# A change to a kernel

A Trainium2 kernel in raw Bass. Each change is traced through the code before it is run; then its result is given, and at the end why.

## The inputs

From the reference program:

~~~python
kernel_name = 'mk_cond_seq_d1_seqx_r4_389f8b'
_drawn_inputs = setup_inputs
def setup_inputs(seed: int=0):
    np.random.seed(seed)
    _w = jnp.asarray
    def _rec_inputs():
        import jax
        import jax.numpy as jnp
        _rk = jax.random.key(seed)
        x = -0.0003929 + 0.9999 * jax.random.normal(jax.random.fold_in(_rk, 1), (32, 256, 256), jnp.float32)
        _lenS = 256 - jax.random.randint(jax.random.fold_in(_rk, 7), (32,), 0, max(1, 256 // 4) + 1, jnp.int32)
        _lenS2 = 256 - jax.random.randint(jax.random.fold_in(_rk, 8), (32,), 0, max(1, 256 // 4) + 1, jnp.int32)
        cond_256 = -0.0209273 + 1.04763 * jax.random.normal(jax.random.fold_in(_rk, 11), (32, 64), jnp.float32)
        return (x, cond_256)
    x, cond_256 = _rec_inputs()
    def _L0_cond_setup():
        import jax, jax.numpy as jnp
        import numpy as np
        EPS = 1e-06
        def act_quant(x):
            scale = 127.0 / jnp.clip(jnp.max(jnp.abs(x), axis=-1, keepdims=True), 1e-05, None)
            return jnp.clip(jnp.round(x * scale), -128.0, 127.0) / scale
        def weight_quant(w):
            scale = 1.0 / jnp.clip(jnp.mean(jnp.abs(w)), 1e-05, None)
            return jnp.clip(jnp.round(w * scale), -1.0, 1.0) / scale
        key = jax.random.key(seed)
        k0, k1, k2, k3, k4 = jax.random.split(key, 5)
        B, S, D, FF, C = (4, 1024, 256, 1024, 64)
        return {'x': jax.random.normal(k0, (B, S, D), jnp.float32), 'cond': jax.random.normal(k1, (B, C), jnp.float32), 'norm_w': jax.random.normal(k2, (D, C), jnp.float32) * 0.02, 'up_w': jax.random.normal(k3, (2 * FF, D), jnp.float32) * 0.02, 'down_w': jax.random.normal(k4, (D, FF), jnp.float32) * 0.02}
    _L0_cond_all = _L0_cond_setup()
    _L0_cond_in = {k: v for k, v in _L0_cond_all.items() if k in ('norm_w', 'up_w', 'down_w')}
    del _L0_cond_all
    return {'x': x, 'cond_256': cond_256, 'L0_cond_norm_w': _L0_cond_in['norm_w'], 'L0_cond_up_w': _L0_cond_in['up_w'], 'L0_cond_down_w': _L0_cond_in['down_w']}
def setup_inputs(seed=0):
    import zlib
    import numpy as np
    out = dict(_drawn_inputs(seed))
    spreads = {}
    factors = {'cond_256': 8.0, 'L0_cond_norm_w': 8.0}
    for name, (base, spread) in spreads.items():
        noise = np.random.default_rng([zlib.crc32(name.encode()), seed]).standard_normal(out[name].shape)
        drawn = base * np.exp(spread * noise) if base else spread * noise
        out[name] = jnp.asarray(drawn.astype(out[name].dtype))
    for name, factor in factors.items():
        out[name] = (out[name] * factor).astype(out[name].dtype)
    return out
~~~

## The kernel

This version passes the check below.

~~~python
from contextlib import ExitStack
import concourse.bass as bass
from concourse import mybir
P = 128
def build(nc, x, x_t, cond_t, norm_w_t, up_w_t, down_w_t, out):
    fp32, fp32r, bf16, i16 = mybir.dt.float32, mybir.dt.float32r, mybir.dt.bfloat16, mybir.dt.int16
    ALU, ACT, AX = mybir.AluOpType, mybir.ActivationFunctionType, mybir.AxisListType
    B, _, _, D = x.shape
    D = x.shape[3]
    TPB = x.shape[2]
    C = cond_t.shape[0]
    KD = D // P
    NP = up_w_t.shape[0]
    W = up_w_t.shape[4]
    FF = NP * W
    KF = FF // P
    TILES = B * TPB
    UNIT = 4
    UNITS = TILES // UNIT
    RMS_EPS = 1e-6
    CLIP = 1e-5
    ROUND = 1.5 * 2.0 ** 23
    LAG = 3
    ctx = ExitStack()
    with ctx:
        def sb(name, shape, dt):
            return ctx.enter_context(nc.sbuf_tensor(name, shape, dt))
        def ps(name, shape, dt):
            return ctx.enter_context(nc.psum_tensor(name, shape, dt))
        def sem(name):
            return ctx.enter_context(nc.semaphore(name))
        up_raw = sb("up_raw", [P, NP * 2, KD, W], fp32)
        up_hi = sb("up_hi", [P, NP * 2, KD, W], fp32r)
        up_lo = sb("up_lo", [P, NP * 2, KD, W], fp32r)
        down_raw = sb("down_raw", [P, KF, D], fp32)
        down_tmp = sb("down_tmp", [P, KF, D], fp32)
        down_t = sb("down_t", [P, KF, D], bf16)
        cond_sb = sb("cond_sb", [C, B], fp32)
        norm_sb = sb("norm_sb", [C, D], fp32)
        scale_t = sb("scale_t", [P, KD, B], fp32)
        ones = sb("ones", [P, P], fp32)
        minus_half = sb("minus_half", [P, 1], fp32)
        rms_eps = sb("rms_eps", [P, 1], fp32)
        abs_sum = sb("abs_sum", [P, 1], fp32)
        mean_abs = sb("mean_abs", [P, 1], fp32)
        down_scale = sb("down_scale", [P, 1], fp32)
        x_all = sb("x_all", [P, B, TPB, D], fp32)
        xt_in = [sb(f"xt_in{i}", [P, KD, TPB, P], fp32) for i in range(2)]
        scaled = [sb(f"scaled{i}", [P, KD, P], fp32) for i in range(2)]
        a_hi = [sb(f"a_hi{i}", [P, KD, P], fp32r) for i in range(2)]
        a_lo = [sb(f"a_lo{i}", [P, KD, P], fp32r) for i in range(2)]
        squares = [sb(f"squares{i}", [P, D], fp32) for i in range(2)]
        mean_sq = sb("mean_sq", [P, UNIT], fp32)
        mean_sq_eps = sb("mean_sq_eps", [P, UNIT], fp32)
        rstd = sb("rstd", [P, UNIT], fp32)
        gelu = [sb(f"gelu{i}", [P, W], fp32) for i in range(NP)]
        h = [sb(f"h{i}", [P, FF], fp32) for i in range(2)]
        h_max = sb("h_max", [P, UNIT], fp32)
        q_step = sb("q_step", [P, UNIT], fp32)
        q_scale = sb("q_scale", [P, UNIT], fp32)
        y_scale = sb("y_scale", [P, UNIT], fp32)
        q_rounded = [sb(f"q_rounded{i}", [P, FF], fp32) for i in range(2)]
        q = [sb(f"q{i}", [P, FF], bf16) for i in range(2)]
        q_t = [sb(f"q_t{i}", [P, KF, P], bf16) for i in range(UNIT)]
        y_sb = [sb(f"y_sb{i}", [P, TPB, D], fp32) for i in range(2)]
        p_gate = [ps(f"p_gate{i}", [P, W], fp32) for i in range(NP)]
        p_val = [ps(f"p_val{i}", [P, W], fp32) for i in range(NP)]
        p_y = [ps(f"p_y{i}", [P, 512], fp32) for i in range(2)]
        up_in = [sem(f"up_in{i}") for i in range(NP * 2 * KD)]
        down_in = sem("down_in")
        cond_in = sem("cond_in")
        norm_in = sem("norm_in")
        xt_landed = [sem(f"xt_landed{i}") for i in range(2)]
        x_landed = [sem(f"x_landed{i}") for i in range(2)]
        stored = [sem(f"stored{i}") for i in range(2)]
        consts_ready = sem("consts_ready")
        pool_step = sem("pool_step")
        dve_step = sem("dve_step")
        scale_done = sem("scale_done")
        scale_ready = sem("scale_ready")
        up_hi_ready = sem("up_hi_ready")
        up_lo_ready = sem("up_lo_ready")
        abs_ready = sem("abs_ready")
        total_done = sem("total_done")
        ternary_step = sem("ternary_step")
        down_ready = sem("down_ready")
        y_scale_ready = sem("y_scale_ready")
        a_ready = sem("a_ready")
        squares_done = sem("squares_done")
        rstd_ready = sem("rstd_ready")
        gate_done = sem("gate_done")
        val_done = sem("val_done")
        gelu_done = sem("gelu_done")
        h_done = sem("h_done")
        q_rounded_ready = sem("q_rounded_ready")
        q_ready = sem("q_ready")
        qt_landed = [sem(f"qt_landed{i}") for i in range(UNIT)]
        y_done = sem("y_done")
        y_ready = sem("y_ready")
        def units(eng, body, last=None):
            body(0, True)
            with eng.Fori(1, UNITS) as u:
                body(u, False)
        block = ctx.enter_context(nc.Block())
        @block.sync
        def _(sp):
            def load_xt(u, i):
                sp.dma_start(xt_in[i][:, :, :, :], x_t[bass.ds(2 * u + i, 1)]).then_inc(xt_landed[i], 16)
            def load_x(u, i):
                b = 2 * u + i
                sp.dma_start(x_all[:, bass.ds(b, 1), :, :],
                             x[bass.ds(b, 1)].rearrange("b p j d -> p b j d")).then_inc(x_landed[i], 16)
            def store(u, i):
                b = 2 * u + i
                sp.wait_ge(y_ready, UNIT * u + TPB * i + TPB)
                sp.dma_start(out[bass.ds(b, 1)].rearrange("b p j d -> p b j d"),
                             y_sb[i][:, :, :].rearrange("p (b j) d -> p b j d", b=1)).then_inc(stored[i], 16)
            tiles = sp.alloc_register("tiles")
            def transpose(u, j):
                count = UNIT * u + j + 1
                if not isinstance(u, int):
                    sp.reg_mov(tiles, count)
                    count = tiles
                sp.wait_ge(q_ready, 1)
                sp.wait_ge(q_ready, count)
                sp.dma_start_transpose(q_t[j][:, :, :], q[j % 2][:, :]).then_inc(qt_landed[j], 16)
            def load_up(c):
                for k in range(KD):
                    sp.dma_start(up_raw[:, c, k, :], up_w_t[c // 2, c % 2, :, k, :]).then_inc(up_in[c * KD + k], 16)
            load_xt(0, 0)
            load_up(0)
            load_up(1)
            load_x(0, 0)
            load_up(2)
            load_up(3)
            sp.dma_start(down_raw[:, :, :], down_w_t).then_inc(down_in, 16)
            load_xt(0, 1)
            load_x(0, 1)
            def unit(u, first, last):
                for j in range(UNIT):
                    i = j // TPB
                    if j >= 1:
                        transpose(u, j - 1)
                    elif not first:
                        transpose(u - 1, UNIT - 1)
                    if j % TPB == 0 and not first:
                        store(u - 1, i)
                    if j % TPB == TPB - 1 and not last:
                        sp.wait_ge(a_ready, UNIT * u + TPB * (i + 1))
                        sp.wait_ge(squares_done, UNIT * u + TPB * (i + 1))
                        load_xt(u + 1, i)
                        load_x(u + 1, i)
            unit(0, True, False)
            with sp.Fori(1, UNITS - 1) as u:
                unit(u, False, False)
            unit(UNITS - 1, False, True)
            transpose(UNITS - 1, UNIT - 1)
            for i in range(2):
                store(UNITS - 1, i)
            for i in range(2):
                sp.wait_ge(stored[i], 16 * (UNITS + 1))
        @block.gpsimd
        def _(pool):
            pool.memset(ones[:, :], 1.0).then_inc(consts_ready, 1)
            pool.memset(minus_half[:, :], -0.5).then_inc(pool_step, 1)
            pool.memset(rms_eps[:, :], RMS_EPS).then_inc(pool_step, 1)
            pool.wait_ge(pool_step, 2)
            pool.wait_ge(scale_ready, 1)
            BEFORE, PER_TILE = 2, 3
            def tile(u, j, first):
                i, half, s = j // TPB, j % TPB, j % 2
                t = UNIT * u + j
                step = BEFORE + PER_TILE * t
                b = 2 * u + i
                if half == 0:
                    pool.wait_ge(xt_landed[i], 16 * (u + 1))
                if not (first and j < 2):
                    pool.wait_ge(val_done, NP * (t - 1))
                scale = scale_t[:, :, bass.ds(b, 1)].to_broadcast([P, KD, P])
                def mean():
                    pool.wait_ge(squares_done, t + 1)
                    pool.tensor_tensor(mean_sq_eps[:, j:j + 1], mean_sq[:, j:j + 1], rms_eps[:, :],
                                       ALU.add).then_inc(pool_step, 1)
                def product():
                    pool.tensor_tensor(scaled[s][:, :, :], xt_in[i][:, :, half, :], scale,
                                       ALU.mult).then_inc(pool_step, 1)
                    pool.tensor_tensor(a_hi[s][:, :, :], xt_in[i][:, :, half, :], scale,
                                       ALU.mult).then_inc(pool_step, 1)
                def low_part():
                    pool.tensor_tensor(a_lo[s][:, :, :], scaled[s][:, :, :], a_hi[s][:, :, :].bitcast(fp32),
                                       ALU.subtract).then_inc(a_ready, 1)
                if first:
                    product()
                    pool.wait_ge(pool_step, step + 2)
                    low_part()
                    mean()
                    pool.wait_ge(pool_step, step + 3)
                else:
                    mean()
                    product()
                    pool.wait_ge(pool_step, step + 3)
                    low_part()
                pool.tensor_tensor(rstd[:, j:j + 1], mean_sq_eps[:, j:j + 1], minus_half[:, :],
                                   ALU.pow).then_inc(rstd_ready, 1)
            def unit(u, first):
                for j in range(UNIT):
                    tile(u, j, first)
            units(pool, unit)
        @block.scalar
        def _(act):
            def square(u, j, first=False):
                if not (first and j < 2):
                    act.wait_ge(squares_done, UNIT * u + j - 1)
                i = j // TPB
                if j % TPB == 0:
                    act.wait_ge(x_landed[i], 16 * (u + 1))
                b = 2 * u + i
                act.activation(squares[j % 2][:, :], x_all[:, bass.ds(b, 1), j % TPB, :].rearrange("p b d -> p (b d)"), ACT.Square,
                               scale=D ** -0.5, accum_out=mean_sq[:, j:j + 1]).then_inc(squares_done, 1)
            def integers(u, j, first):
                t = UNIT * u + j
                act.wait_ge(q_rounded_ready, t + 1)
                if not (first and j < 2):
                    before = (u, j - 2) if j >= 2 else (u - 1, j - 2 + UNIT)
                    act.wait_ge(qt_landed[before[1]], 16 * (before[0] + 1))
                act.activation(q[j % 2][:, :], q_rounded[j % 2][:, :], ACT.Copy, bias=-ROUND).then_inc(q_ready, 1)
            act.preload_act_table(ACT.Gelu)
            act.dma_start(cond_sb[:, :], cond_t).then_inc(cond_in, 16)
            act.dma_start(norm_sb[:, :], norm_w_t).then_inc(norm_in, 16)
            for c in range(NP * 2):
                for k in range(KD):
                    act.wait_ge(up_in[c * KD + k], 16)
                    act.activation(up_hi[:, c, k, :], up_raw[:, c, k, :], ACT.Copy).then_inc(up_hi_ready, 1)
                if c == 1:
                    square(0, 0, True)
            square(0, 1, True)
            def unit(u, first, last=False):
                for j in range(UNIT):
                    t = UNIT * u + j
                    act.wait_ge(rstd_ready, t + 1)
                    for c in range(NP):
                        act.wait_ge(gate_done, NP * t + c + 1)
                        if not (first and j == 0):
                            act.wait_ge(h_done, NP * (t - 1) + c + 1)
                        act.activation(gelu[c][:, :], p_gate[c][:, :], ACT.Gelu,
                                       scale=rstd[:, j:j + 1]).then_inc(gelu_done, 1)
                        if c == 0 and j >= 1:
                            integers(u, j - 1, first)
                        elif c == 0 and not first:
                            integers(u - 1, UNIT - 1, False)
                    if first and j == 0:
                        act.wait_ge(down_in, 16)
                        act.activation(down_tmp[:, :, :], down_raw[:, :, :], ACT.Abs,
                                       accum_out=abs_sum[:, :]).then_inc(abs_ready, 1)
                    if j + 2 < UNIT:
                        square(u, j + 2)
                    elif not last:
                        square(u + 1, j + 2 - UNIT)
            unit(0, True)
            with act.Fori(1, UNITS - 1) as u:
                unit(u, False)
            unit(UNITS - 1, False, last=True)
            integers(UNITS - 1, UNIT - 1, False)
        @block.vector
        def _(dve):
            for i in range(2):
                dve.sem_inc(stored[i], 16)
            dve.wait_ge(scale_done, 1)
            nc.vector.tensor_scalar(scale_t[:, :, :], p_y[0][:, 0:KD * B].rearrange("p (k b) -> p k b", k=KD),
                                    1.0, None, ALU.add).then_inc(scale_ready, 1)
            for c in range(NP * 2 * KD):
                dve.wait_ge(up_hi_ready, c + 1)
                cols = (slice(None), c // KD, c % KD, slice(None))
                nc.vector.tensor_tensor(up_lo[cols], up_raw[cols], up_hi[cols].bitcast(fp32),
                                        ALU.subtract).then_inc(up_lo_ready, 1)
            def ternary():
                dve.wait_ge(total_done, 1)
                nc.vector.tensor_scalar(mean_abs[:, :], p_y[1][:, 0:1], 1.0 / (FF * D), CLIP,
                                        ALU.mult, ALU.max).then_inc(ternary_step, 1)
                dve.wait_ge(ternary_step, 1)
                nc.vector.reciprocal(down_scale[:, :], mean_abs[:, :]).then_inc(ternary_step, 1)
                dve.wait_ge(ternary_step, 2)
                nc.vector.tensor_scalar(down_tmp[:, :, :], down_raw[:, :, :], down_scale[:, 0:1], ROUND,
                                        ALU.mult, ALU.add).then_inc(ternary_step, 1)
                dve.wait_ge(ternary_step, 3)
                nc.vector.tensor_scalar(down_tmp[:, :, :], down_tmp[:, :, :], ROUND, 1.0,
                                        ALU.subtract, ALU.min).then_inc(ternary_step, 1)
                dve.wait_ge(ternary_step, 4)
                nc.vector.tensor_scalar(down_t[:, :, :], down_tmp[:, :, :], -1.0, None,
                                        ALU.max).then_inc(down_ready, 1)
            PER_TILE = 3
            def finish(u, j):
                i, half = j // TPB, j % TPB
                t = UNIT * u + j
                dve.wait_ge(y_done, t + 1)
                dve.wait_ge(y_scale_ready, t + 1)
                if half == 0:
                    dve.wait_ge(stored[i], 16 * (u + 1))
                nc.vector.scalar_tensor_tensor(y_sb[i][:, half, :], p_y[j % 2][:, 0:D], y_scale[:, j:j + 1],
                                               x_all[:, bass.ds(2 * u + i, 1), half, :].rearrange("p b d -> p (b d)"),
                                               op0=ALU.mult, op1=ALU.add).then_inc(y_ready, 1)
            def unit(u, first):
                for j in range(UNIT):
                    t, s = UNIT * u + j, j % 2
                    step = PER_TILE * t
                    dve.wait_ge(rstd_ready, t + 1)
                    for c in range(NP):
                        dve.wait_ge(val_done, NP * t + c + 1)
                        dve.wait_ge(gelu_done, NP * t + c + 1)
                        nc.vector.scalar_tensor_tensor(h[s][:, c * W:(c + 1) * W], p_val[c][:, :],
                                                       rstd[:, j:j + 1], gelu[c][:, :],
                                                       op0=ALU.mult, op1=ALU.mult).then_inc(h_done, 1)
                        if c == 0:
                            if j >= LAG:
                                finish(u, j - LAG)
                            elif not first:
                                finish(u - 1, j - LAG + UNIT)
                    dve.wait_ge(h_done, NP * (t + 1))
                    nc.vector.tensor_reduce(h_max[:, j:j + 1], h[s][:, :], axis=AX.X, op=ALU.max,
                                            apply_absolute_value=True).then_inc(dve_step, 1)
                    dve.wait_ge(dve_step, step + 1)
                    nc.vector.tensor_scalar(q_step[:, j:j + 1], h_max[:, j:j + 1], CLIP, 1.0 / 127.0,
                                            ALU.max, ALU.mult).then_inc(dve_step, 1)
                    dve.wait_ge(dve_step, step + 2)
                    nc.vector.reciprocal(q_scale[:, j:j + 1], q_step[:, j:j + 1]).then_inc(dve_step, 1)
                    if not (first and j < 2):
                        dve.wait_ge(q_ready, t - 1)
                    dve.wait_ge(dve_step, step + 3)
                    nc.vector.tensor_scalar(q_rounded[s][:, :], h[s][:, :], q_scale[:, j:j + 1], ROUND,
                                            ALU.mult, ALU.add).then_inc(q_rounded_ready, 1)
                    if first and j == 0:
                        ternary()
                    nc.vector.tensor_scalar(y_scale[:, j:j + 1], q_step[:, j:j + 1], mean_abs[:, 0:1], None,
                                            ALU.mult).then_inc(y_scale_ready, 1)
            unit(0, True)
            with dve.Fori(1, UNITS) as u:
                unit(u, False)
            for j in range(UNIT - LAG, UNIT):
                finish(UNITS - 1, j)
        @block.tensor
        def _(pe):
            pe.wait_ge(cond_in, 16)
            pe.wait_ge(norm_in, 16)
            for k in range(KD):
                last = nc.tensor.matmul(p_y[0][:, k * B:(k + 1) * B], norm_sb[:, k * P:(k + 1) * P], cond_sb[:, :],
                                        start=True, stop=True)
            last.then_inc(scale_done, 1)
            def up(u, j, c, first):
                s = j % 2
                t = UNIT * u + j
                if c == 0:
                    pe.wait_ge(a_ready, t + 1)
                for which, bank, done, read in ((0, p_gate[c], gate_done, gelu_done), (1, p_val[c], val_done, h_done)):
                    col = 2 * c + which
                    if not (first and j == 0):
                        pe.wait_ge(read, NP * (t - 1) + c + 1)
                    products = [(a_lo[s], up_hi, up_hi_ready), (a_hi[s], up_lo, up_lo_ready), (a_hi[s], up_hi, None)]
                    for n, (a, w, part) in enumerate(products):
                        for k in range(KD):
                            if first and j == 0 and part is not None:
                                pe.wait_ge(part, col * KD + k + 1)
                            last = nc.tensor.matmul(bank[:, :], a[:, k, :], w[:, col, k, :],
                                                    start=(n == 0 and k == 0),
                                                    stop=(n == len(products) - 1 and k == KD - 1))
                    last.then_inc(done, 1)
            def down(u, j, first):
                t = UNIT * u + j
                pe.wait_ge(qt_landed[j], 16 * (u + 1))
                if not (first and j < 2):
                    pe.wait_ge(y_ready, t - 1)
                elif j == 0:
                    pe.wait_ge(down_ready, 1)
                for k in range(KF):
                    last = nc.tensor.matmul(p_y[j % 2][:, 0:D], q_t[j][:, k, :], down_t[:, k, :],
                                            start=(k == 0), stop=(k == KF - 1))
                last.then_inc(y_done, 1)
            def unit(u, first):
                for j in range(UNIT):
                    up(u, j, 0, first)
                    if j >= LAG:
                        down(u, j - LAG, first)
                    elif not first:
                        down(u - 1, j - LAG + UNIT, False)
                    if first and j == 1:
                        pe.wait_ge(consts_ready, 1)
                        pe.wait_ge(abs_ready, 1)
                        nc.tensor.matmul(p_y[1][:, 0:1], ones[:, :], abs_sum[:, :], start=True,
                                         stop=True).then_inc(total_done, 1)
                    up(u, j, 1, first)
            unit(0, True)
            with pe.Fori(1, UNITS) as u:
                unit(u, False)
            for j in range(UNIT - LAG, UNIT):
                down(UNITS - 1, j, False)
def kernel(x, cond_256, L0_cond_norm_w, L0_cond_up_w, L0_cond_down_w):
    import numpy as np
    import concourse.bacc as bacc
    from concourse.bass_utils import run_bass_kernel_spmd
    B, S, D = x.shape
    KD, TPB = D // P, S // P
    FF = L0_cond_down_w.shape[1]
    W = 512
    tokens = np.ascontiguousarray(x).reshape(B, P, TPB, D)
    laid = {
        "x": tokens,
        "x_t": np.ascontiguousarray(tokens.reshape(B, P, TPB, KD, P).transpose(0, 4, 3, 2, 1)),
        "cond_t": np.ascontiguousarray(np.asarray(cond_256).T),
        "norm_w_t": np.ascontiguousarray(np.asarray(L0_cond_norm_w).T),
        "up_w_t": np.ascontiguousarray(
            np.asarray(L0_cond_up_w).reshape(2, FF // W, W, KD, P)[::-1].transpose(1, 0, 4, 3, 2)),
        "down_w_t": np.ascontiguousarray(np.asarray(L0_cond_down_w).reshape(D, FF // P, P).transpose(2, 1, 0)),
    }
    nc = bacc.Bacc("TRN2", target_bir_lowering=False, num_devices=1)
    args = [nc.dram_tensor(name, a.shape, mybir.dt.from_np(a.dtype), kind="ExternalInput").ap()
            for name, a in laid.items()]
    out = nc.dram_tensor("out", (B, P, TPB, D), mybir.dt.float32, kind="ExternalOutput").ap()
    build(nc, *args, out)
    r = run_bass_kernel_spmd(nc, [laid], core_ids=[0])
    return r.results[0]["out"].reshape(B, S, D)
~~~

## The check

Each version is built for the chip and then run in the instruction-level simulator with its race detector on. The run must end, and the outputs must be finite and agree with the reference within bounds. A version can fail by a data race, a semaphore race, a deadlock, NaN or inf, wrong values, a read of memory that it has not written, or a refusal by the build. The simulator fills memory that was never written with NaN and refuses most reads of bytes that still belong to an earlier tile. The race detector takes semaphore waits and drains, with what follows from them, as order. Queue order serves between TensorE's matmuls and transposes, except in the row-tile case below; on another engine it does not order a compute instruction's write after an earlier compute instruction's read, whatever the distance. It also counts as data races, when nothing orders them, two engines on one PSUM bank and 32-partition quadrant, reads included; two matmuls from different row tiles of one tiling mode into one bank and quadrant; and two Pool instructions in which different Q7 cores both read or both write the same 16 partitions, the cores being counted from each operand's start partition. A wait on an engine's compute instruction covers its earlier compute instructions. Most reads of SBUF or PSUM bytes last written under another tensor's name are refused, padding included.

## Change 1, to the kernel above

~~~diff
--- before.py
+++ after.py
@@ -20,6 +20,7 @@
     RMS_EPS = 1e-6
     CLIP = 1e-5
     ROUND = 1.5 * 2.0 ** 23
+    WARM = (6, 8)
     LAG = 3
     ctx = ExitStack()
     with ctx:
@@ -61,7 +62,7 @@
         y_scale = sb("y_scale", [P, UNIT], fp32)
         q_rounded = [sb(f"q_rounded{i}", [P, FF], fp32) for i in range(2)]
         q = [sb(f"q{i}", [P, FF], bf16) for i in range(2)]
-        q_t = [sb(f"q_t{i}", [P, KF, P], bf16) for i in range(UNIT)]
+        q_t = [sb(f"q_t{i}", [P, KF, P], bf16) for i in range(2 * UNIT)]
         y_sb = [sb(f"y_sb{i}", [P, TPB, D], fp32) for i in range(2)]
         p_gate = [ps(f"p_gate{i}", [P, W], fp32) for i in range(NP)]
         p_val = [ps(f"p_val{i}", [P, W], fp32) for i in range(NP)]
@@ -86,6 +87,7 @@
         down_ready = sem("down_ready")
         y_scale_ready = sem("y_scale_ready")
         a_ready = sem("a_ready")
+        a_hi_ready = sem("a_hi_ready")
         squares_done = sem("squares_done")
         rstd_ready = sem("rstd_ready")
         gate_done = sem("gate_done")
@@ -94,9 +96,11 @@
         h_done = sem("h_done")
         q_rounded_ready = sem("q_rounded_ready")
         q_ready = sem("q_ready")
-        qt_landed = [sem(f"qt_landed{i}") for i in range(UNIT)]
+        qt_landed = [sem(f"qt_landed{i}") for i in range(2 * UNIT)]
         y_done = sem("y_done")
         y_ready = sem("y_ready")
+        def slot(u, j):
+            return (j + UNIT, 1) if isinstance(u, int) and u == UNITS - 1 else (j, u + 1)
         def units(eng, body, last=None):
             body(0, True)
             with eng.Fori(1, UNITS) as u:
@@ -123,15 +127,18 @@
                     count = tiles
                 sp.wait_ge(q_ready, 1)
                 sp.wait_ge(q_ready, count)
-                sp.dma_start_transpose(q_t[j][:, :, :], q[j % 2][:, :]).then_inc(qt_landed[j], 16)
+                n, _ = slot(u, j)
+                sp.dma_start_transpose(q_t[n][:, :, :], q[j % 2][:, :]).then_inc(qt_landed[n], 16)
             def load_up(c):
                 for k in range(KD):
                     sp.dma_start(up_raw[:, c, k, :], up_w_t[c // 2, c % 2, :, k, :]).then_inc(up_in[c * KD + k], 16)
+            sp.dma_start(cond_sb[:, :], cond_t).then_inc(cond_in, 16)
+            sp.dma_start(norm_sb[:, :], norm_w_t).then_inc(norm_in, 16)
             load_xt(0, 0)
             load_up(0)
             load_up(1)
+            load_up(2)
             load_x(0, 0)
-            load_up(2)
             load_up(3)
             sp.dma_start(down_raw[:, :, :], down_w_t).then_inc(down_in, 16)
             load_xt(0, 1)
@@ -143,7 +150,7 @@
                         transpose(u, j - 1)
                     elif not first:
                         transpose(u - 1, UNIT - 1)
-                    if j % TPB == 0 and not first:
+                    if j % TPB == 0 and not first and not last:
                         store(u - 1, i)
                     if j % TPB == TPB - 1 and not last:
                         sp.wait_ge(a_ready, UNIT * u + TPB * (i + 1))
@@ -155,8 +162,9 @@
                 unit(u, False, False)
             unit(UNITS - 1, False, True)
             transpose(UNITS - 1, UNIT - 1)
-            for i in range(2):
-                store(UNITS - 1, i)
+            for u in (UNITS - 2, UNITS - 1):
+                for i in range(2):
+                    store(u, i)
             for i in range(2):
                 sp.wait_ge(stored[i], 16 * (UNITS + 1))
         @block.gpsimd
@@ -170,7 +178,7 @@
             def tile(u, j, first):
                 i, half, s = j // TPB, j % TPB, j % 2
                 t = UNIT * u + j
-                step = BEFORE + PER_TILE * t
+                step = BEFORE + 1 + PER_TILE * (t - 1)
                 b = 2 * u + i
                 if half == 0:
                     pool.wait_ge(xt_landed[i], 16 * (u + 1))
@@ -189,7 +197,10 @@
                 def low_part():
                     pool.tensor_tensor(a_lo[s][:, :, :], scaled[s][:, :, :], a_hi[s][:, :, :].bitcast(fp32),
                                        ALU.subtract).then_inc(a_ready, 1)
-                if first:
+                if first and j == 0:
+                    mean()
+                    pool.wait_ge(pool_step, BEFORE + 1)
+                elif first:
                     product()
                     pool.wait_ge(pool_step, step + 2)
                     low_part()
@@ -222,16 +233,15 @@
                 act.wait_ge(q_rounded_ready, t + 1)
                 if not (first and j < 2):
                     before = (u, j - 2) if j >= 2 else (u - 1, j - 2 + UNIT)
-                    act.wait_ge(qt_landed[before[1]], 16 * (before[0] + 1))
+                    n, count = slot(*before)
+                    act.wait_ge(qt_landed[n], 16 * count)
                 act.activation(q[j % 2][:, :], q_rounded[j % 2][:, :], ACT.Copy, bias=-ROUND).then_inc(q_ready, 1)
             act.preload_act_table(ACT.Gelu)
-            act.dma_start(cond_sb[:, :], cond_t).then_inc(cond_in, 16)
-            act.dma_start(norm_sb[:, :], norm_w_t).then_inc(norm_in, 16)
             for c in range(NP * 2):
                 for k in range(KD):
                     act.wait_ge(up_in[c * KD + k], 16)
                     act.activation(up_hi[:, c, k, :], up_raw[:, c, k, :], ACT.Copy).then_inc(up_hi_ready, 1)
-                if c == 1:
+                if c == 2:
                     square(0, 0, True)
             square(0, 1, True)
             def unit(u, first, last=False):
@@ -268,26 +278,41 @@
             dve.wait_ge(scale_done, 1)
             nc.vector.tensor_scalar(scale_t[:, :, :], p_y[0][:, 0:KD * B].rearrange("p (k b) -> p k b", k=KD),
                                     1.0, None, ALU.add).then_inc(scale_ready, 1)
+            dve.wait_ge(xt_landed[0], 16)
+            dve.wait_ge(scale_ready, 1)
+            for k in range(KD):
+                last = nc.vector.tensor_scalar(a_hi[0][:, k, :], xt_in[0][:, k, 0, :], scale_t[:, k, 0:1], None,
+                                               ALU.mult)
+            last.then_inc(a_hi_ready, 1)
+            dve.wait_ge(a_hi_ready, 1)
+            for k in range(KD):
+                last = nc.vector.scalar_tensor_tensor(a_lo[0][:, k, :], xt_in[0][:, k, 0, :], scale_t[:, k, 0:1],
+                                                      a_hi[0][:, k, :].bitcast(fp32),
+                                                      op0=ALU.mult, op1=ALU.subtract)
+            last.then_inc(a_ready, 1)
             for c in range(NP * 2 * KD):
                 dve.wait_ge(up_hi_ready, c + 1)
                 cols = (slice(None), c // KD, c % KD, slice(None))
                 nc.vector.tensor_tensor(up_lo[cols], up_raw[cols], up_hi[cols].bitcast(fp32),
                                         ALU.subtract).then_inc(up_lo_ready, 1)
-            def ternary():
-                dve.wait_ge(total_done, 1)
-                nc.vector.tensor_scalar(mean_abs[:, :], p_y[1][:, 0:1], 1.0 / (FF * D), CLIP,
-                                        ALU.mult, ALU.max).then_inc(ternary_step, 1)
-                dve.wait_ge(ternary_step, 1)
-                nc.vector.reciprocal(down_scale[:, :], mean_abs[:, :]).then_inc(ternary_step, 1)
-                dve.wait_ge(ternary_step, 2)
-                nc.vector.tensor_scalar(down_tmp[:, :, :], down_raw[:, :, :], down_scale[:, 0:1], ROUND,
-                                        ALU.mult, ALU.add).then_inc(ternary_step, 1)
-                dve.wait_ge(ternary_step, 3)
-                nc.vector.tensor_scalar(down_tmp[:, :, :], down_tmp[:, :, :], ROUND, 1.0,
-                                        ALU.subtract, ALU.min).then_inc(ternary_step, 1)
-                dve.wait_ge(ternary_step, 4)
-                nc.vector.tensor_scalar(down_t[:, :, :], down_tmp[:, :, :], -1.0, None,
-                                        ALU.max).then_inc(down_ready, 1)
+            def ternary(stage):
+                if stage == 0:
+                    dve.wait_ge(total_done, 1)
+                    nc.vector.tensor_scalar(mean_abs[:, :], p_y[1][:, 0:1], 1.0 / (FF * D), CLIP,
+                                            ALU.mult, ALU.max).then_inc(ternary_step, 1)
+                    dve.wait_ge(ternary_step, 1)
+                    nc.vector.reciprocal(down_scale[:, :], mean_abs[:, :]).then_inc(ternary_step, 1)
+                    dve.wait_ge(ternary_step, 2)
+                    nc.vector.tensor_scalar(down_tmp[:, :, :], down_raw[:, :, :], down_scale[:, 0:1], ROUND,
+                                            ALU.mult, ALU.add).then_inc(ternary_step, 1)
+                if stage == 1:
+                    dve.wait_ge(ternary_step, 3)
+                    nc.vector.tensor_scalar(down_tmp[:, :, :], down_tmp[:, :, :], ROUND, 1.0,
+                                            ALU.subtract, ALU.min).then_inc(ternary_step, 1)
+                if stage == 2:
+                    dve.wait_ge(ternary_step, 4)
+                    nc.vector.tensor_scalar(down_t[:, :, :], down_tmp[:, :, :], -1.0, None,
+                                            ALU.max).then_inc(down_ready, 1)
             PER_TILE = 3
             def finish(u, j):
                 i, half = j // TPB, j % TPB
@@ -299,7 +324,7 @@
                 nc.vector.scalar_tensor_tensor(y_sb[i][:, half, :], p_y[j % 2][:, 0:D], y_scale[:, j:j + 1],
                                                x_all[:, bass.ds(2 * u + i, 1), half, :].rearrange("p b d -> p (b d)"),
                                                op0=ALU.mult, op1=ALU.add).then_inc(y_ready, 1)
-            def unit(u, first):
+            def unit(u, first, last=False):
                 for j in range(UNIT):
                     t, s = UNIT * u + j, j % 2
                     step = PER_TILE * t
@@ -310,7 +335,9 @@
                         nc.vector.scalar_tensor_tensor(h[s][:, c * W:(c + 1) * W], p_val[c][:, :],
                                                        rstd[:, j:j + 1], gelu[c][:, :],
                                                        op0=ALU.mult, op1=ALU.mult).then_inc(h_done, 1)
-                        if c == 0:
+                        if first and j == 1 and c == 0:
+                            ternary(1)
+                        if c == 0 and not last:
                             if j >= LAG:
                                 finish(u, j - LAG)
                             elif not first:
@@ -329,22 +356,31 @@
                     nc.vector.tensor_scalar(q_rounded[s][:, :], h[s][:, :], q_scale[:, j:j + 1], ROUND,
                                             ALU.mult, ALU.add).then_inc(q_rounded_ready, 1)
                     if first and j == 0:
-                        ternary()
+                        ternary(0)
+                    if first and j == 1:
+                        ternary(2)
                     nc.vector.tensor_scalar(y_scale[:, j:j + 1], q_step[:, j:j + 1], mean_abs[:, 0:1], None,
                                             ALU.mult).then_inc(y_scale_ready, 1)
             unit(0, True)
-            with dve.Fori(1, UNITS) as u:
+            with dve.Fori(1, UNITS - 1) as u:
                 unit(u, False)
-            for j in range(UNIT - LAG, UNIT):
-                finish(UNITS - 1, j)
+            unit(UNITS - 1, False, last=True)
+            for t in range(TILES - UNIT - LAG, TILES):
+                finish(t // UNIT, t % UNIT)
         @block.tensor
         def _(pe):
+            def warm(n):
+                for _ in range(n):
+                    nc.tensor.matmul(p_val[1][:, 0:P], ones[:, :], ones[:, :], start=True, stop=True)
+            pe.wait_ge(consts_ready, 1)
+            warm(WARM[0])
             pe.wait_ge(cond_in, 16)
             pe.wait_ge(norm_in, 16)
             for k in range(KD):
                 last = nc.tensor.matmul(p_y[0][:, k * B:(k + 1) * B], norm_sb[:, k * P:(k + 1) * P], cond_sb[:, :],
                                         start=True, stop=True)
             last.then_inc(scale_done, 1)
+            warm(WARM[1])
             def up(u, j, c, first):
                 s = j % 2
                 t = UNIT * u + j
@@ -365,33 +401,36 @@
                     last.then_inc(done, 1)
             def down(u, j, first):
                 t = UNIT * u + j
-                pe.wait_ge(qt_landed[j], 16 * (u + 1))
+                n, count = slot(u, j)
+                pe.wait_ge(qt_landed[n], 16 * count)
                 if not (first and j < 2):
                     pe.wait_ge(y_ready, t - 1)
                 elif j == 0:
                     pe.wait_ge(down_ready, 1)
                 for k in range(KF):
-                    last = nc.tensor.matmul(p_y[j % 2][:, 0:D], q_t[j][:, k, :], down_t[:, k, :],
+                    last = nc.tensor.matmul(p_y[j % 2][:, 0:D], q_t[n][:, k, :], down_t[:, k, :],
                                             start=(k == 0), stop=(k == KF - 1))
                 last.then_inc(y_done, 1)
-            def unit(u, first):
+            def unit(u, first, last=False):
                 for j in range(UNIT):
                     up(u, j, 0, first)
-                    if j >= LAG:
+                    if last:
+                        pass
+                    elif j >= LAG:
                         down(u, j - LAG, first)
                     elif not first:
                         down(u - 1, j - LAG + UNIT, False)
                     if first and j == 1:
-                        pe.wait_ge(consts_ready, 1)
                         pe.wait_ge(abs_ready, 1)
                         nc.tensor.matmul(p_y[1][:, 0:1], ones[:, :], abs_sum[:, :], start=True,
                                          stop=True).then_inc(total_done, 1)
                     up(u, j, 1, first)
             unit(0, True)
-            with pe.Fori(1, UNITS) as u:
+            with pe.Fori(1, UNITS - 1) as u:
                 unit(u, False)
-            for j in range(UNIT - LAG, UNIT):
-                down(UNITS - 1, j, False)
+            unit(UNITS - 1, False, last=True)
+            for t in range(TILES - UNIT - LAG, TILES):
+                down(t // UNIT, t % UNIT, False)
 def kernel(x, cond_256, L0_cond_norm_w, L0_cond_up_w, L0_cond_down_w):
     import numpy as np
     import concourse.bacc as bacc
~~~

### Trace

1. The diff in order.
 - `WARM = (6, 8)` is a constant.
 - `q_t` and `qt_landed` grow from 4 to 8.
 - `a_hi_ready` is a new semaphore.
 - `slot(u, j)` sends the last unit to indices 4..7 with count 1.
 - SP: the `cond_sb` and `norm_sb` loads move here from ACT, `load_up(2)` moves before `load_x(0, 0)`, and the stores for unit 14 move to the end.
 - Pool: of `product()`, `low_part()` and `mean()`, tile 0 does only `mean()`, so `step` is renumbered.
 - ACT: `slot` is used in `integers`, and `square(0, 0)` moves after c == 2.
 - DVE: it computes `a_hi[0]` and `a_lo[0]` for tile 0 and increments `a_ready`. `ternary` is split in three. The last unit is peeled and its finishes deferred.
 - PE: warm matmuls into `p_val[1]`, `slot` in `down`, and the last unit peeled with its downs deferred.

2. Constants: B=32, TPB=2, D=256, KD=2, W=512, NP=2, KF=8, TILES=64, UNITS=16. `q_t` grows by 4 x 2 KiB. The large tensors are the up weights (48 KiB), the down weights (20), x_all (64), q_t (16), and h, q_rounded and q (20); the rest is about 22. That makes about 190 KiB of 208, so space holds.

3. Does warming read unwritten bytes or clash on a bank? PE waits `consts_ready` at 1, which follows the memset of `ones`. `p_val[1]` gets [128,128] fp32, and no other engine touches that bank until `val_done`. Later matmuls there come from the same engine and start with `start=True`. The later `abs_sum` matmul lost its own consts wait, but the earlier one covers it. Closed.

4. Pool counts. Before the tiles `pool_step` is 2. Tile 0 adds `mean()`, giving 3 = `BEFORE + 1`. Tile 1: step = 3, product brings it to 5 = step+2, mean to 6 = step+3. Tile 4: step = 12, and three increments make 15 = step+3. The numbering agrees.

5. DVE tile 0. It waits `xt_landed[0]` at 16 and `scale_ready` at 1, then two `tensor_scalar` instructions write `a_hi[0]` as fp32r from SBUF with a [P,1] fp32 scalar, b = 0. The wait on `a_hi_ready` covers both, and then `scalar_tensor_tensor` writes x*scale - a_hi to `a_lo[0]`. The operands are legal, and both halves k are written before `last.then_inc(a_ready, 1)`.

6. `a_ready` now has two incrementing engines: DVE for tile 0, Pool's `low_part` for tiles 1 and up. PE waits `pe.wait_ge(a_ready, t + 1)`, that is 1 for tile 0. Can Pool's increment for tile 1 come before DVE's? Pool passes `scale_ready` at 1, which DVE raises before it starts `a_hi[0]`. Tile 0 in Pool then waits `xt_landed[0]` and `squares_done` at 1, and does `mean()` and the pow.

7. Tile 1 in Pool: `if not (first and j < 2)` skips the val_done wait, and half = 1 skips xt_landed. `product()`, a wait on `pool_step` at 5 (Pool's own), then `low_part()` increments `a_ready`. Could `squares_done` carry DVE's work? ACT's `square(0, 0, True)` follows six `up_hi` copies, each gated only by `up_in` and the x load; ACT waits on nothing from DVE before it. So no chain leads from DVE's `a_lo[0]` to Pool's first increment.

8. The two increments are therefore unordered, and either can raise `a_ready` to 1. PE's wait for tile 0 can be met by Pool's, after which it would read `a_lo[0]` and `a_hi[0]` with DVE's writes unproven. In likely timing DVE is far earlier, but the order is not carried by any wait. The Trainium skill states that engines run in parallel and synchronise only through semaphores, so timing is no order. SP's wait at 2 in unit 0 has the same weakness downstream.

9. `slot` in the last unit. Transposes of tiles 60..63 go to `q_t[4..7]`, count 1. `integers(15, 0)` looks back to (14, 2): index 2, count 15, which matches 15 transposes. `integers(15, 2)` looks back to (15, 0): index 4, count 1. In loops u is symbolic and reaches 14, so plain slots apply. The deferred downs of 57..59 keep `q_t[1..3]` untouched. Agreed.

10. Do the deferrals deadlock? `finish(60)` waits `stored[0]` at 256. DVE's 16 plus stores for units 0..14 (15 x 16) give 256, and `store(14, 0)` needs `y_ready` 58, reached after `finish(57)`. PE's down(59) needs `y_ready` 58, which DVE supplies in its tail. No cycle.

11. What does a deferred `finish` read? It uses `y_scale[:, j:j + 1]`, and `y_scale` still has UNIT = 4 columns. Finishes of 57, 58 and 59 (columns 1, 2, 3) now run after the peeled unit has written columns 0..3 for tiles 60..63. The wait `y_scale_ready >= 58` passes, but column 1 holds tile 61's scale. Tiles 57..59 are thus scaled by other tokens' maxima, whereas `x_all` is per batch and stays right. This yields finite wrong outputs on every schedule, seen only when outputs are compared.

12. `ternary` split: stage 0 in tile 0 reaches `ternary_step` 3, stage 1 in tile 1 after the first h gives 4, stage 2 follows. `mean_abs` is written in stage 0 before the first `y_scale`. PE's `total_done` matmul in j == 1 precedes `up(0, 1, 1)` and needs only `abs_ready`, which ACT raises in tile 0. Closed.

13. Weighing. Two faults stand: the shared `a_ready`, whose wait for 1 can be met by either of two unordered increments, and stale `y_scale` columns for tiles 57..59. Both are certain from the code; the missing order on `a_ready` exists whatever the timing. The first is met at the very start, with the race detector on, while the second needs the run to end and be compared. The forecast is a semaphore race on `a_ready`, with wrong values as the next likeliest.

Verdict before the run: it fails with a semaphore race (chance of passing: 3 in 100).

### Result

The version failed with a semaphore race.

~~~text
SemaphoreRace: Pool (I-215) increments semaphore 129:a_ready from 1 to 2 and is not ordered after PE (I-1026)'s wait for it >= 1, which can be met by DVE (I-608) (incremented it to 1) and also by this update: on hardware the wait may pass after either.
~~~

## Trying a fix

Steps 6 to 8 found it: `a_ready` going from 1 to 2 is Pool's tile 1 `low_part` (I-215), unordered against PE's wait for 1 (I-1026), which DVE's I-608 should meet. Pool must wait for DVE's increment first. Step 11's overwritten `y_scale` columns need separate slots too.

~~~diff
--- before.py
+++ after.py
@@ -60,5 +60,5 @@
         q_step = sb("q_step", [P, UNIT], fp32)
         q_scale = sb("q_scale", [P, UNIT], fp32)
-        y_scale = sb("y_scale", [P, UNIT], fp32)
+        y_scale = sb("y_scale", [P, 2 * UNIT], fp32)
         q_rounded = [sb(f"q_rounded{i}", [P, FF], fp32) for i in range(2)]
         q = [sb(f"q{i}", [P, FF], bf16) for i in range(2)]
@@ -201,4 +201,5 @@
                     mean()
                     pool.wait_ge(pool_step, BEFORE + 1)
+                    pool.wait_ge(a_ready, 1)
                 elif first:
                     product()
@@ -317,4 +318,5 @@
             def finish(u, j):
                 i, half = j // TPB, j % TPB
+                n, _ = slot(u, j)
                 t = UNIT * u + j
                 dve.wait_ge(y_done, t + 1)
@@ -322,5 +324,5 @@
                 if half == 0:
                     dve.wait_ge(stored[i], 16 * (u + 1))
-                nc.vector.scalar_tensor_tensor(y_sb[i][:, half, :], p_y[j % 2][:, 0:D], y_scale[:, j:j + 1],
+                nc.vector.scalar_tensor_tensor(y_sb[i][:, half, :], p_y[j % 2][:, 0:D], y_scale[:, n:n + 1],
                                                x_all[:, bass.ds(2 * u + i, 1), half, :].rearrange("p b d -> p (b d)"),
                                                op0=ALU.mult, op1=ALU.add).then_inc(y_ready, 1)
@@ -360,5 +362,6 @@
                     if first and j == 1:
                         ternary(2)
-                    nc.vector.tensor_scalar(y_scale[:, j:j + 1], q_step[:, j:j + 1], mean_abs[:, 0:1], None,
+                    n, _ = slot(u, j)
+                    nc.vector.tensor_scalar(y_scale[:, n:n + 1], q_step[:, j:j + 1], mean_abs[:, 0:1], None,
                                             ALU.mult).then_inc(y_scale_ready, 1)
             unit(0, True)
~~~

Pool's first `a_ready` increment now follows DVE's, so only DVE can meet the wait for 1, and SP's wait for 2 covers both engines. DVE needs nothing from Pool's tiles to get there, so no cycle arises. Tiles 60 to 63 write `y_scale` columns 4 to 7, leaving columns 1 to 3 for the deferred finishes, for 16 more bytes per partition. A hidden fault in the peeled tail is the remaining risk. Chance of passing: 88 in 100.

The patched version passed the check.

The run confirms that the wait closes the `a_ready` race; the patched version was not run on a chip. The patch cures the fault, but it holds Pool's tile 0 `pow` and tile 1 `product()` too, though only tile 1's `low_part()` needed holding. That overlap is given up. The `y_scale` hunks were never run alone, so the run does not prove them needed; their columns agree with the code.

## Why change 1 failed

The message reports an increment that could also meet a wait that does not count it. Such an increment is safe when it is ordered after the wait, or after the increments that the wait counts; Pool's was ordered after neither, and the patch orders it after DVE's increment. In the kernel before, Pool alone incremented `a_ready`.

A chip could be harmed: PE's first matmuls read `a_lo[0]` before any `up_lo_ready` wait, so after Pool's increment nothing orders DVE's write before them. No run on a chip showed a bad read.

The trace in hindsight. The forecast was right, and step 7 decided it.

Step 8 is false on "would read `a_lo[0]` and `a_hi[0]`": `a_hi[0]` is first read after the `up_lo_ready` wait, which covers DVE's earlier writes; only `a_lo[0]` is exposed. Its "SP's wait at 2 in unit 0 has the same weakness" is false: Pool's tile 2 waits `val_done` at 2, behind those `up_lo_ready` waits, so 2 needs both DVE and tile 1.

Step 12's "needs only `abs_ready`" is false: the matmul also queues behind `up(0, 1, 0)`, which waits `a_ready` 2, `gelu_done` 1 and `h_done` 1.

Step 11's stale `y_scale` columns stand in the code, but no run showed the wrong values; the patched version lacks them, with `2 * UNIT` columns indexed by `slot`.

To carry over. When one tile's work moves to another engine but keeps the old counting semaphore, check for each wait whether an increment that it does not count could meet it, and whether a semaphore chain orders that increment after the wait or after the increments that the wait counts.
